# A change to a kernel

A Trainium2 kernel in Tile. Each change is traced through the code before it is run; then its result is given, and at the end why.

## The inputs

From the reference program:

~~~python
kernel_name = 'mk_seq_preln_d1_jaxref_r4_86b858'
def setup_inputs(seed: int=0):
    np.random.seed(seed)
    _w = jnp.asarray
    def _L0_attn_setup():
        import math
        import jax, jax.numpy as jnp
        import numpy as np
        N_EMBD = 256
        N_HEAD = 16
        HEAD_DIM = N_EMBD // N_HEAD
        def alibi_slopes(n_heads):
            start = 2.0 ** (-2.0 ** (-(math.log2(n_heads) - 3)))
            return np.array([start * start ** i for i in range(n_heads)], dtype=np.float32)
        key = jax.random.key(seed)
        k1, k2, k3 = jax.random.split(key, 3)
        B, T, C = (2, 512, N_EMBD)
        x = jax.random.normal(k1, (B, T, C), dtype=jnp.float32)
        w_attn = jax.random.normal(k2, (3 * C, C), dtype=jnp.float32) * (1.0 / math.sqrt(C))
        w_proj = jax.random.normal(k3, (C, C), dtype=jnp.float32) * (1.0 / math.sqrt(C))
        return {'x': x, 'w_attn': w_attn, 'w_proj': w_proj}
    _L0_attn_in = _L0_attn_setup()
    def _L0_ffn_setup():
        import jax, jax.numpy as jnp
        import numpy as np
        H = 16
        E = 8
        EPS = 1e-05
        def _layernorm(x, g, b):
            mu = jnp.mean(x, axis=-1, keepdims=True)
            var = jnp.mean(jnp.square(x - mu), axis=-1, keepdims=True)
            return (x - mu) * jax.lax.rsqrt(var + EPS) * g + b
        key = jax.random.key(seed)
        T, B, C = (256, 8, 256)
        ks = jax.random.split(key, 12)
        s = 0.02
        return {'x': jax.random.normal(ks[0], (T, B, C), jnp.float32), 'in_proj_w': jax.random.normal(ks[1], (3 * C, C), jnp.float32) * s, 'in_proj_b': jnp.zeros((3 * C,), jnp.float32), 'out_w': jax.random.normal(ks[2], (C, C), jnp.float32) * s, 'out_b': jnp.zeros((C,), jnp.float32), 'ln1_g': jnp.ones((C,), jnp.float32), 'ln1_b': jnp.zeros((C,), jnp.float32), 'router_w': jax.random.normal(ks[3], (E, C), jnp.float32) * s, 'router_b': jnp.zeros((E,), jnp.float32), 'w1': jax.random.normal(ks[4], (E, C, C), jnp.float32) * s, 'b1': jnp.zeros((E, C), jnp.float32), 'w2': jax.random.normal(ks[5], (E, C, C), jnp.float32) * s, 'b2': jnp.zeros((E, C), jnp.float32), 'ln2_g': jnp.ones((C,), jnp.float32), 'ln2_b': jnp.zeros((C,), jnp.float32)}
    _L0_ffn_in = _L0_ffn_setup()
    _d = {'L0_attn_x': _L0_attn_in['x'], 'L0_attn_w_attn': _L0_attn_in['w_attn'], 'L0_attn_w_proj': _L0_attn_in['w_proj'], 'L0_ffn_in_proj_w': _L0_ffn_in['in_proj_w'], 'L0_ffn_in_proj_b': _L0_ffn_in['in_proj_b'], 'L0_ffn_out_w': _L0_ffn_in['out_w'], 'L0_ffn_out_b': _L0_ffn_in['out_b'], 'L0_ffn_ln1_g': _L0_ffn_in['ln1_g'], 'L0_ffn_ln1_b': _L0_ffn_in['ln1_b'], 'L0_ffn_router_w': _L0_ffn_in['router_w'], 'L0_ffn_router_b': _L0_ffn_in['router_b'], 'L0_ffn_w1': _L0_ffn_in['w1'], 'L0_ffn_b1': _L0_ffn_in['b1'], 'L0_ffn_w2': _L0_ffn_in['w2'], 'L0_ffn_b2': _L0_ffn_in['b2'], 'L0_ffn_ln2_g': _L0_ffn_in['ln2_g'], 'L0_ffn_ln2_b': _L0_ffn_in['ln2_b']}
    _x0 = _d['L0_attn_x']
    _d['L0_attn_x'] = jax.random.normal(jax.random.fold_in(jax.random.key(seed), 1), (4, 1024, 256), dtype=_x0.dtype)
    del _x0
    return _d
~~~

## The kernel

This version passes the check below. Parts that the changes do not touch are left out, as marked.

~~~python
import math
from contextlib import ExitStack
import concourse.bass as bass
import concourse.tile as tile
from concourse import mybir
# ... lines 6 to 11 stand in the diff
AX = mybir.AxisListType
PSUM = bass.MemoryType.PSUM
P = 128
B, T, C = 4, 1024, 256
H, D, E = 16, 16, 8
S = 32
G = H // 4
NT = T // P
CC = C // P
QC = 512
EPS = 1e-5
W = 256
PC = W // P
NC = T // W
VD = D + 1
VS = (H - 1) * VD + S + 1
FIRST = (0, 1, 2, 3, 4, 5)
N_COLUMNS = NT * B
N_FIRST = -(-(len(FIRST) * B * P - (E - 1) * (P - 1)) // P)
N_TILES = N_COLUMNS + E - 2
# ... lines 32 to 36 left out
N_PROBS = 7
TURNED = 2
EARLY = 0
N_OWN = 4
N_GIVEN = 18
N_W1 = 3
# ... lines 43 to 55 stand in the diff
def general_layer(ctx: ExitStack, tc: tile.TileContext, x, wq, wk, wv, wp, w_in, w_out, w_r,
               w1, b1, w2, b2, rows, consts, pick, out):
    nc = tc.nc
    pool = lambda name, bufs, **k: tc.tile_pool(name=name, bufs=bufs, **k)
    keep = ctx.enter_context(pool("keep", 1))
    small = ctx.enter_context(pool("small", 4))
    con = keep.tile([P, N_CONST], F32, tag="con", name="con")
    xs = [keep.tile([P, NT, C], F32, tag=f"x{b}", name=f"x{b}") for b in range(B)]
    x_in = lambda b: x[b].rearrange("(n p) c -> p n c", p=P)
    half = NT // 2
    nc.sync.dma_start(xs[0][:, :half], x_in(0)[:, :half])
    nc.scalar.dma_start(con, consts)
    nc.sync.dma_start(xs[0][:, half:], x_in(0)[:, half:])
    first = ExitStack()
    pad = first.enter_context(pool("pad", 1))
    def load(name, src, shape, engine=nc.sync, into=keep):
        t = into.tile(shape, F32, tag=name, name=name)
        engine.dma_start(t, src)
        return t
    wq_sb = load("wq", wq, [P, CC, G * P], nc.scalar, pad)
    wk_sb = load("wk", wk, [P, CC, G * P], nc.scalar, pad)
    wv_sb = load("wv", wv, [P, CC, C], nc.scalar, pad)
    for b in range(1, B):
        nc.sync.dma_start(xs[b], x_in(b))
    wp_sb = load("wp", wp, [P, CC, C], into=pad)
# ... lines 81 to 86 left out
    row_sb = load("rows", rows.partition_broadcast(P), [P, N_ROWS])
    ident = con[:, IDENT:IDENT + P]
    bf = keep.tile([P, 3 * P], BF16, tag="bf", name="bf")
# ... lines 90 to 96 left out
    def row(at, n=C):
# ... lines 98 to 119 left out
    with first as part:
# ... lines 121 to 126 left out
        values, lowest = [], []
# ... lines 128 to 163 left out
        def largest(b, g):
            name = f"{b}_{g}"
            xt = turned[b]
            qt = heads.tile([P, T], F32, tag="q", name=f"q_{name}")
            kt = heads.tile([P, T], F32, tag="k", name=f"k_{name}")
# ... lines 169 to 190 left out
            for i in range(NT):
                for c in range(i // half + 1):
                    own = c == i // half
                    width = (i % half + 1) * P if own else QC
                    for pair in range(2):
                        ps = ps_s.tile([P, 2, QC], F32, tag="s", name=f"sq_{name}")
# ... lines 197 to 227 left out
        def attend(b, g, ys):
            qt, kt = ready.pop((b, g))
            vt = values[b % 2]
            name = f"{b}_{g}"
            for c in range(T // QC):
# ... lines 233 to 242 left out
                for kb in range(n_k):
                    own = kb >= half * c
                    off = (kb - half * c) * P if own else 0
                    for pair in range(2):
                        ps = ps_s.tile([P, 2, QC], F32, tag="s", name=f"sk_{name}")
# ... lines 248 to 259 left out
                        waiting.append((kb, off, pair, pt))
# ... lines 261 to 317 left out
    with ExitStack() as part:
# ... lines 319 to 333 left out
        def front(i):
# ... lines 335 to 352 left out
            for t in range(B):
                pr = act.tile([P, B, C], F32, tag="pr", name=f"pr_{i}_{t}")
# ... lines 355 to 369 left out
            for t in range(B):
                pr = act.tile([P, B, C], F32, tag="pr", name=f"pv_{i}_{t}")
# ... lines 372 to 414 left out
            before = act.tile([P, B, E, E], F32, tag="before", name=f"before_{i}", bufs=1)
            equal = act.tile([P, B, E, E], F32, tag="equal", name=f"equal_{i}", bufs=1)
            other = key.unsqueeze(2).to_broadcast([P, B, E, E])
            own = key.unsqueeze(3).to_broadcast([P, B, E, E])
# ... lines 419 to 427 left out
            iota = wide(con[:, IOTA:IOTA + E])
# ... lines 429 to 491 left out
        for _ in front(0):
# ... lines 493 to 501 left out
def fast_layer(ctx: ExitStack, tc: tile.TileContext, odd, x, wq, wk, wv, wp, w_in, w_out, w_r,
# ... lines 503 to 505 left out
    keep = ctx.enter_context(pool("keep", 1))
    small = ctx.enter_context(pool("small", 4))
    dram = ctx.enter_context(pool("dram", 1, space=bass.MemoryType.DRAM))
    xpool = ctx.enter_context(pool("xpool", X_BUFS))
    fact = ctx.enter_context(pool("fact", 1))
# ... lines 511 to 514 left out
    pad = attention.enter_context(pool("pad", 1))
# ... lines 516 to 519 left out
    def const(name, shape, dtype=F32, into=keep):
        return into.tile(shape, dtype, tag=name, name=name)
    def load(name, src, shape, engine=nc.sync, into=keep):
        t = const(name, shape, into=into)
        engine.dma_start(t, src)
# ... lines 525 to 527 left out
    batches = [(c, b) for c in range(NC) for b in range(B)]
    units = [(n, 0, PC if n < (NC - 1) * B else 1) for n in range(NC * B)]
    units += [(n, i, 1) for i in range(1, PC) for n in range((NC - 1) * B, NC * B)]
    last_unit = len(units) - 1
    xs = {}
    def load_x(n):
        c, b = batches[n]
        t = xpool.tile([P, PC, C], F32, tag="x", name=f"x_{c}_{b}")
        nc.sync.dma_start(
            t, x[b].rearrange("(n p) c -> p n c", p=P)[:, PC * c:PC * (c + 1)]
        )
        xs[c, b] = t
    low_con = load("low_con", consts[:, SLOPES:], [P, N_CONST - SLOPES], nc.scalar)
    con = lambda at, n=1: low_con[:, at - SLOPES:at - SLOPES + n]
    load_x(0)
    ident = load("ident", consts[:, IDENT:IDENT + P], [P, P], nc.scalar)
    slotted = fact.tile([P, 2, CC, G * P], F32, tag="qkv", name="slotted")
    nc.sync.dma_start(slotted[:, 0], wq)
    nc.scalar.dma_start(slotted[:, 1], wk)
# ... lines 547 to 559 stand in the diff
    w_out_sb = const("w_out", [P, CC, C + E])
    nc.sync.dma_start(w_out_sb[:, :, :C], w_out)
    w_r_sb = load("w_r", w_r, [P, CC, E])
    columns = const("columns", [P, 4, CC])
    for k, at in enumerate((G1, B1, B_OUT, B_IN + 2 * C)):
        nc.sync.dma_start(columns[:, k], rows[at:at + C].rearrange("(c p) -> p c", p=P))
    row_sb = load("rows", rows[G1:].partition_broadcast(P), [P, N_ROWS - G1])
    def row(at, n=C):
        return row_sb[:, at - G1:at - G1 + n]
    def wide(a):
        return a.unsqueeze(1).to_broadcast([P, B] + list(a.shape)[1:])
    minus_half = const("minus_half", [P, 1])
    nc.vector.memset(minus_half, -0.5)
# ... lines 573 to 585 stand in the diff
    nc.vector.tensor_single_scalar(number_i, number_i, S - 1, op=ALU.bitwise_and)
    number = const("number", [P, 1])
# ... lines 588 to 623 stand in the diff
            for kind, shape in (("stats", [6]), ("mv", [2]), ("rstd", []))
        ]
    def norm_one(tiles, i, src):
        stats, mv, _ = tiles
        nc.vector.bn_stats(stats[:, i], src)
        nc.vector.bn_aggr(mv[:, i], stats[:, i])
    def norm_end(tiles, n):
        _, mv, rstd = tiles
        nc.vector.tensor_scalar(rstd[:, :n], mv[:, :n, 1], EPS, None, ALU.add)
        return mv, rstd
    def norm_stats(src, n, name, tag=""):
        tiles = norm_tiles(name, tag)
        for i in range(n):
            norm_one(tiles, i, src(i))
        return norm_end(tiles, n)
    def norm_root(rstd, n):
        nc.gpsimd.tensor_tensor(
            rstd[:, :n], rstd[:, :n], minus_half.to_broadcast([P, n]), ALU.pow
        )
    def norm_apply(dst, src, n, mv, rstd, name, scalar=False):
# ... lines 644 to 648 left out
        for i in range(n):
            if scalar:
                nc.scalar.activation(
                    dst(i), src(i), AF.Identity, bias=shift[:, i:i + 1], scale=rstd[:, i:i + 1]
                )
            else:
# ... lines 655 to 661 stand in the diff
            dram.tile(shape + [size * P], F32, tag=f"{name}_{u}", name=f"{name}_{u}")
            for u, (n, i, size) in enumerate(units)
        ]
        for name, shape in (("y", [G, P]), ("r", [H]))
    )
    all_sums = const("sums", [P, B * NT * H])
    sums, at = [], 0
    for n, i, size in units:
        sums.append(all_sums[:, at:at + size * H])
        at += size * H
    wqk = const("wqk", [P, 2, CC, C], into=pad)
    held = {}
    def x_norm(n, stage):
        c, b = batches[n]
        src = lambda i: xs[c, b][:, i]
        if stage == 0:
            held["norm", n] = norm_stats(src, PC, f"x_{n}", "_x")
        elif stage == 1:
            norm_root(held["norm", n][1], PC)
        else:
            xn = act.tile([P, PC, C], F32, tag="xn", name=f"xn_{n}")
            norm_apply(lambda i: xn[:, i], src, PC, *held.pop(("norm", n)), f"x_{n}")
            held["xn", n] = xn
    def turn(n):
        xn = held.pop(("xn", n))
        xt = act.tile([P, CC, W], F32, tag="xt", name=f"xt_{n}", bufs=2)
        pm = bank(f"xtp_{n}")
        for cc in range(CC):
            for i in range(PC):
                nc.tensor.transpose(
                    pm[:, cc * W + i * P:cc * W + (i + 1) * P],
                    xn[:, i, cc * P:(cc + 1) * P], ident,
                )
        nc.scalar.copy(xt.rearrange("p c w -> p (c w)"), pm)
        held["xt", n] = xt
    def project_qk(n, half):
        c, b = batches[n]
        xt = held["xt", n]
        pm = bank(f"qkp_{n}_{half}")
        for k in range(2):
            for cc in range(CC):
                nc.tensor.matmul(
# ... lines 704 to 719 stand in the diff
        pm = bank(f"vp_{n}")
        for i in range(PC):
            for cc in range(CC):
                nc.tensor.matmul(
                    pm[:, i * C:(i + 1) * C], xt[:, cc, i * P:(i + 1) * P], wv_sb[:, cc],
# ... lines 725 to 733 stand in the diff
        n, i, _ = units[u]
        c, b = batches[n]
        known = NT if i else PC * c
        if known:
            nc.sync.dma_start(values[b % 2][:, :known], v_of[b][:, :known])
# ... lines 739 to 755 stand in the diff
        some = QC // (size * P)
        return [
            (kb, max(0, kb - first) * P)
            for kb in range(some * r, min(some * (r + 1), first + size))
        ]
    def n_rounds(u):
        n, i, size = units[u]
        return -(-(batches[n][0] * PC + i + size) // (QC // (size * P)))
# ... lines 764 to 782 stand in the diff
            pt = probs.tile([P, 2, QC], F32, tag="p", name=f"p_{name}_{pair}")
            nc.scalar.activation(
                pt[:, :, :width], ps[pair][:, :, :width], AF.Exp, scale=1.0 / math.sqrt(D)
            )
            pts.append(pt)
        if own:
            for pt in pts:
                blocks = pt.rearrange("p j (n q) -> p j n q", q=W)[:, :, :, 0:P]
                if size == 1:
                    blocks = pt[:, :, width - P:width].unsqueeze(2)
                nc.gpsimd.affine_select(
                    blocks, blocks, pattern=[[0, 2], [0, size], [1, P]],
                    compare_op=ALU.is_ge, fill=0.0, base=0, channel_multiplier=-1,
                )
        return pts
    def weigh(u, g, r, pts):
        n, i, size = units[u]
        c, b = batches[n]
        vt = values[b % 2]
        own = r == n_rounds(u) - 1
        last = u == last_unit
        if r == 0 and g % 2 == 0:
            held["pv"] = ps_v.tile([P, 2, W], F32, tag="v", name=f"pv_{u}_{g}")
        elif r == 0 and last:
            held["pv"] = bank(f"pv_{u}_{g}").rearrange("p (g w) -> p g w", w=W)
        pv = held["pv"][:, g % 2, :size * P]
        at_p = 0
        for k, (kb, off) in enumerate(blocks_of(u, r)):
            to = at_p + size * P - off
            for h in range(4):
                at = (4 * g + h) * VD
                nc.tensor.matmul(
                    pv[h * S:(h + 1) * S, off:], vt[:, kb, at:at + S],
                    pts[h // 2][:, h % 2, at_p:to],
# ... lines 817 to 821 left out
        if not last or g % 2 == 0:
            held["yt", g // 2] = ends.tile([P, 2, W], F32, tag="yt", name=f"yt_{u}_{g}", bufs=2)
# ... lines 824 to 839 left out
    def invert(u):
        width = units[u][2] * H
# ... lines 842 to 846 left out
    def load_y(u):
        width = units[u][2] * P
# ... lines 849 to 852 left out
        some = P // D
# ... lines 854 to 863 left out
    def add_attended(u, pm):
        n, i, size = units[u]
        at = xs[batches[n]][:, i:i + size].rearrange("p n c -> p (n c)")
        nc.vector.tensor_tensor(at, at, pm[:, :size * C], ALU.add)
    def project(u):
        yc, _ = held.pop(("y", u))
        pm = bank(f"op_{u}")
# ... lines 871 to 880 left out
        at = slice(j * S, (j + 1) * S)
        nc.gpsimd.tensor_copy(slot_sum[at, at], at_row[at].to_broadcast([S, S]))
    def load_slotted():
        held["wp"] = []
        for pair in range(G // 2):
            w = xpool.tile([P, 2, C], F32, tag="x", name=f"wp_slots{pair}")
            nc.gpsimd.memset(w, 0.0)
            for j in range(4):
                nc.sync.dma_start(
                    w[j * S:j * S + D],
                    wp[:, pair].rearrange("(g j d) c -> j d g c", g=2, d=D)[j],
                )
            held["wp"].append(w)
    def normalise(g):
        if g % 2 == 0:
            held["yn", g // 2] = ends.tile([P, 2, W], F32, tag="su", name=f"yn_{g}", bufs=2)
        yt, yn = (held[k, g // 2][:, g % 2, :P] for k in ("yt", "yn"))
        pm = bank(f"sum_{g}")[:, :P]
        nc.tensor.matmul(pm, slot_sum, yt, start=True, stop=True)
        nc.vector.reciprocal(yn, pm)
        nc.vector.tensor_tensor(yn, yn, yt, ALU.mult)
    def project_slots():
        pm = bank(f"op_{last_unit}")
        for g in range(G):
            nc.tensor.matmul(
                pm[:, :C], held["yn", g // 2][:, g % 2, :P], held["wp"][g // 2][:, g % 2],
                start=g == 0, stop=g == G - 1,
            )
        add_attended(last_unit, pm)
    def numbered(name, shape, pattern, up=0, base=0, dtype=F32, into=keep):
        n = const(name + "_i", shape, I32, into)
        nc.gpsimd.iota(n, pattern=pattern, base=base, channel_multiplier=up)
        if dtype is I32:
            return n
        t = const(name, shape, dtype, into)
        nc.vector.tensor_copy(t, n)
        return t
    lower = const("lower", [P, P], BF16)
    ones_bf = const("ones_bf", [P, P], BF16)
    one_e = const("one_e", [P, E])
    b_bf = [const(f"b{k}_bf", [P, C], BF16) for k in (1, 2)]
# ... lines 922 to 929 stand in the diff
        nc.vector.memset(one_e, 1.0)
        for t in b_bf + [in_bf, out_bf]:
            nc.vector.memset(t, 0.0)
        for t in given:
            nc.gpsimd.memset(t, 0.0)
    class Routing:
        def __init__(self):
            self.placed = 0
        def prepare(self):
            self.so_far = const("so_far", [P, E], BF16)
            nc.vector.memset(self.so_far, 0.0)
            self.rows_of = dram.tile([N_COLUMNS * P, 2 * C], F32, tag="rows", name="rows")
            self.numbers = numbered("numbers", [P, N_TILES], [[1, N_TILES]])
            self.firsts = numbered("firsts", [P, len(FIRST) * B], [[P, len(FIRST) * B]])
            self.row_of = numbered("row_of", [P, N_COLUMNS], [[1, N_COLUMNS]])
            self.expert, self.rank = (
                const(name, [P, NT, B]) for name in ("expert", "rank")
            )
            self.by_128, self.left, self.tile_of, self.late = (
                const(name, [P, N_COLUMNS]) for name in ("by_128", "left", "tile_of", "late")
            )
            self.own = const("own", [P, N_COLUMNS, E])
            self.at_place = const("at_place", [P, len(FIRST) * B, P], BF16)
        def split(self, lo, hi):
            flat = self.rank.rearrange("p k t -> p (k t)")[:, lo:hi]
            whole = keep.tile([P, hi - lo], I32, tag="whole", name=f"whole{lo}")
            nc.vector.tensor_copy(whole, flat)
            nc.vector.tensor_single_scalar(whole, whole, 7, op=ALU.logical_shift_right)
            by = self.by_128[:, lo:hi]
            nc.vector.tensor_copy(by, whole)
            nc.vector.scalar_tensor_tensor(
                self.left[:, lo:hi], by, -float(P), flat, ALU.mult, ALU.add
            )
        def spread_first(self, lo, hi):
            self.split(lo, hi)
            self.spread(self.at_place[:, lo:hi], lo, hi)
        def spread(self, at_place, lo, hi):
            nc.vector.tensor_tensor(
                at_place, places.unsqueeze(1).to_broadcast([P, hi - lo, P]),
                self.left[:, lo:hi].unsqueeze(2).to_broadcast([P, hi - lo, P]), ALU.is_equal,
            )
        def found_first(self, lo, hi):
            own = self.own[:, lo:hi]
            nc.vector.tensor_tensor(
                own, con(IOTA, E).unsqueeze(1).to_broadcast([P, hi - lo, E]),
                self.expert.rearrange("p k t -> p (k t)")[:, lo:hi].unsqueeze(2).to_broadcast(
                    [P, hi - lo, E]
                ), ALU.is_equal,
            )
        def count_first(self):
            pm = bank("counts")
            nc.tensor.matmul(pm[:, :E], ones_bf, self.so_far, start=True, stop=True)
# ... lines 982 to 988 stand in the diff
            )
            tiles = const("tiles0", [P, E])
            nc.vector.tensor_reduce(tiles, full, AX.X, ALU.add)
            return tiles
        def count_all(self, hot):
            self.all = bank("counts_all")[:, :E]
            for k, of_one in enumerate([self.so_far] + [hot[:, t] for t in range(B)]):
                nc.tensor.matmul(self.all, ones_bf, of_one, start=k == 0, stop=k == B)
        def looked_up(self, dst, own, of_expert, name):
            n = own.shape[1]
            told = keep.tile([P, N_COLUMNS, E], F32, tag="looked", name=name)[:, :n]
            nc.vector.tensor_tensor(
                told, own, of_expert.unsqueeze(1).to_broadcast([P, n, E]), ALU.mult
            )
# ... lines 1003 to 1009 stand in the diff
            )
            whose = const(name, [P, n])
            nc.vector.tensor_reduce(whose, past, AX.X, ALU.add)
            return whose
        def tabulate_first(self):
# ... lines 1015 to 1018 left out
            before = const("before0", [P, E])
            nc.vector.tensor_tensor(before, self.until, self.tiles, ALU.subtract)
            yield "E", 2.2
            n = len(FIRST) * B
            tile_of, late_, by = (a[:, :n] for a in (self.tile_of, self.late, self.by_128))
            self.found_first(0, n)
            own = self.own[:, :n]
            self.looked_up(late_, own, self.tiles, "full_of")
            nc.vector.tensor_tensor(late_, by, late_, ALU.is_ge)
            yield "E", 2.2
            self.looked_up(tile_of, own, before, "before_of")
            nc.vector.tensor_tensor(tile_of, tile_of, by, ALU.add)
            nowhere = const("nowhere", [P, n])
            nc.vector.scalar_tensor_tensor(
                nowhere, late_, float(N_TILES), tile_of, ALU.mult, ALU.add
            )
            yield from self.tabulate(
                0, 0, N_FIRST, nowhere, self.past(0, N_TILES, self.until, "whose0")
            )
        def prepare_rest(self, stage):
            n = len(FIRST) * B
            if stage == 0:
                tile_of, late_ = self.tile_of[:, :n], self.late[:, :n]
# ... lines 1042 to 1054 left out
        def tabulate_rest(self):
            lo, hi = N_COLUMNS - B, N_COLUMNS
# ... lines 1057 to 1062 left out
            rest = const("rest", [P, E])
# ... lines 1064 to 1067 left out
            before = const("before1", [P, E])
# ... lines 1069 to 1078 left out
            def whose():
                both = self.past(N_FIRST, N_TILES, until, "whose1")
# ... lines 1081 to 1089 left out
        def tabulate(self, n, first, end, tile_of, whose):
# ... lines 1091 to 1142 left out
            rows_, out_rows = (table(name, [P, n_tiles], I32) for name in ("rows_", "out_rows"))
# ... lines 1144 to 1179 left out
    def prepare_biases(stage):
        if stage == 0:
            b1_rows = fact.tile([E, C], F32, tag="equal", name="b1_rows")
# ... lines 1183 to 1186 left out
            b2_rows = fact.tile([E, C], F32, tag="before", name="b2_rows")
# ... lines 1188 to 1198 left out
        src, three = held["biases"][stage - 1]
        if three is out_bf:
            nc.vector.tensor_tensor(src, src, router["passed"][0:1, :C], ALU.add)
        n, width = src.shape
        rest = fact.tile([n, width], F32, tag="pr", name="rest", bufs=2)
# ... lines 1204 to 1251 left out
        pm = bank("router")
# ... lines 1253 to 1273 left out
    def front(i, fact, more, last):
# ... lines 1275 to 1338 left out
        for t in range(B):
# ... lines 1340 to 1342 left out
            pr = fact.tile([P, B, C], F32, tag="pr", name=f"pr_{i}_{t}", bufs=2)
# ... lines 1344 to 1354 left out
        nc.scalar.activation(sc, sc, AF.Exp, scale=1.0 / math.sqrt(D))
# ... lines 1356 to 1362 left out
        def weighted(t):
            pr = fact.tile([P, B, C], F32, tag="pr", name=f"pv_{i}_{t}", bufs=2)
# ... lines 1365 to 1371 left out
        if last:
# ... lines 1373 to 1385 left out
            for t in range(B):
# ... lines 1387 to 1389 left out
                pr = weighted(t)
# ... lines 1391 to 1393 left out
        else:
            ctx_ = fact.tile([P, B, C], F32, tag="ctx", name=f"ctx_{i}")
            for t in range(B):
                yield "E", 2.3
                pr = weighted(t)
# ... lines 1399 to 1443 left out
        nc.vector.tensor_tensor(key, key, wide(router["rest"]), ALU.add)
# ... lines 1445 to 1448 left out
        before = fact.tile([P, B, E, E], F32, tag="before", name=f"before_{i}")
        equal = fact.tile([P, B, E, E], F32, tag="equal", name=f"equal_{i}")
        their = key.unsqueeze(2).to_broadcast([P, B, E, E])
        own = key.unsqueeze(3).to_broadcast([P, B, E, E])
# ... lines 1453 to 1462 left out
        iota = wide(con(IOTA, E))
# ... lines 1464 to 1476 left out
        pm = bank(f"place_{i}")
# ... lines 1478 to 1502 left out
    late = {}
    class Tile:
# ... lines 1505 to 1542 left out
        def stages(self):
            work, ps, j, name = late["work"], late["ps"], self.j, self.name
# ... lines 1545 to 1573 left out
            if late["n_oe"] % 2 == 0:
                if late["wide"] and late["n_oe"] % 4:
                    late["oe"] = bank(f"oe_{name}").rearrange("p (k c) -> p k c", c=C)
                else:
                    late["oe"] = ps.tile([P, 2, C], F32, tag="o", name=f"oe_{name}", bufs=3)
# ... lines 1579 to 1589 left out
    def finish_tiles(two):
        n, name = len(two), two[0].name
        for t in two:
            if not t.by_product:
                own = t.hx[:, :C]
# ... lines 1595 to 1681 left out
    queue, running = [], []
    slot = [0]
# ... lines 1684 to 1726 left out
    for u in range(len(units)):
        begins.append(begins[-1] + G * n_rounds(u) // 2)
    of_E, of_D = {}, {}
    def at_E(k, what):
        of_E.setdefault(k, []).append(what)
    def at_D(k, cost, what):
        of_D.setdefault(k, []).append((cost, what))
    def slots_of(n, half):
        return lambda: [fill_slots(n, 2 * half + k) for k in range(2)]
    for u, (n, i, size) in enumerate(units):
# ... lines 1737 to 1739 left out
        if u == n:
            if n > 2:
                at_E(2 * begins[n - 3], lambda n=n: to_load.append(n))
            for k in range(3):
                at_E(2 * q - 7 + k, lambda n=n, k=k: x_norm(n, k))
# ... lines 1745 to 1748 left out
        if u > 1:
            at_E(2 * q + 1, lambda u=u: load_values(u))
        if u < last_unit:
            for at, what in ((3, load_sums), (5, invert), (6, load_y), (9, divide)):
                at_E(2 * e + at, lambda u=u, what=what: what(u))
            at_D(e + 5, 0.9 * size, lambda u=u: project(u))
        if b == B - 1 and u < last_unit:
            at_E(2 * e + 11, lambda c=c, i=i, size=size: queue.extend(
                front(PC * c + i + k, fact, 1, False) for k in range(size)
            ))
# ... lines 1759 to 1772 stand in the diff
            copy(
                wqk[:, k].rearrange("p c (h d) -> p (c h) d", d=D),
# ... lines 1775 to 1786 stand in the diff
    at_E(6, part.prepare)
    for k, at in enumerate((-6, 12, 13, 14, 23)):
        at_E(at, lambda k=k: prepare_biases(k))
    at_D(9, 1.0, lambda: prepare_router(0))
    at_D(10, 1.5, lambda: prepare_router(1))
    at_D(11, 1.2, lambda: prepare_router(2))
# ... lines 1793 to 1802 left out
        for _, what in todo:
            what()
        return take_D(sum(cost for cost, _ in todo))
# ... lines 1806 to 1809 left out
    rounds = [
        (u, g, r) for u in range(len(units)) for g in range(G) for r in range(n_rounds(u))
    ]
    waiting, to_fill = [], []
# ... lines 1814 to 1854 left out
        for lo, hi in ((1, 3), (3, 5), (5, E)):
# ... lines 1856 to 1865 left out
    for _ in range(N_OWN):
# ... lines 1867 to 1882 left out
    late["at_place"] = ends.tile([P, 2 * B, P], BF16, tag="su", name="at_places", bufs=2)
# ... lines 1884 to 1897 left out
        on, kind, end = engine_of[it.kind[0]], it.kind, at + it.cost
# ... lines 1899 to 1912 left out
        at = tile_begin()
        for on, cost in TILE:
# ... lines 1915 to 1919 left out
        for at, what in list(of_late):
# ... lines 1921 to 1923 left out
        at, _, it = min((begin(it) + FIRST_BY * n, n, it) for n, it in enumerate(threads))
# ... lines 1925 to 1930 left out
    for _ in range(HELD_BACK // 2):
        tile_step(False)
    for _ in part.tabulate_rest():
# ... lines 1934 to 1936 left out
    for _ in range(2):
# ... lines 1938 to 1960 left out
def _constants():
# ... lines 1962 to 1965 left out
    con = np.zeros((P, N_CONST), np.float32)
# ... lines 1967 to 1980 left out
def kernel(**inputs):
# ... lines 1982 to 1992 left out
    con, pick = _constants()
# ... lines 1994 to 2016 left out
        nc.dram_tensor(k, v.shape, mybir.dt.from_np(v.dtype), kind="ExternalInput").ap()
# ... lines 2018 to 2024 left out
~~~

## The check

Each version is built for the chip and then run in the instruction-level simulator with its race detector on. The run must end, and the outputs must be finite and agree with the reference within bounds. A version can fail by a data race, a semaphore race, a deadlock, NaN or inf, wrong values, a read of memory that it has not written, or a refusal by the build. The simulator fills memory that was never written with NaN and refuses most reads of bytes that still belong to an earlier tile. Tile gives a tile its slot at its first write; tiles of one tag take their slots in the order in which the code first writes them, while other ready work may be reordered; a deadlock over slots is found when the kernel is built. The race detector takes semaphore waits and drains, with what follows from them, as order. Queue order serves between TensorE's matmuls and transposes, except in the row-tile case below; on another engine it does not order a compute instruction's write after an earlier compute instruction's read, whatever the distance. It also counts as data races, when nothing orders them, two engines on one PSUM bank and 32-partition quadrant, reads included; two matmuls from different row tiles of one tiling mode into one bank and quadrant; and two Pool instructions in which different Q7 cores both read or both write the same 16 partitions, the cores being counted from each operand's start partition. A wait on an engine's compute instruction covers its earlier compute instructions. Most reads of SBUF or PSUM bytes last written under another tensor's name are refused, padding included.

## Change 1, to the kernel above

~~~diff
--- before.py
+++ after.py
@@ -6,6 +6,7 @@
 from concourse._compat import with_exitstack
 F32 = mybir.dt.float32
 BF16 = mybir.dt.bfloat16
+F32R = mybir.dt.float32r
 I32 = mybir.dt.int32
 AF = mybir.ActivationFunctionType
 ALU = mybir.AluOpType
@@ -43,13 +44,14 @@
 HELD_BACK = 5
 TILE = (("PE", 2.6), ("DVE", 1.7), ("ACT", 1.9), ("POOL", 2.3))
 TILE_HALF, LAG, COPIED, FIRST_BY, W1_THERE, LOAD_W2 = 1.3, 0.2, 1.0, 0.1, 22.0, 10.0
-KQ_BUFS = 2
 D_SLOT, E_SLOT, E_LATE = 5.6, 2.5, 3.6
 EXP_ZERO = -126 * math.log(2.0)
 IDENT, MASK_Q, MASK_K, K_ROWS, SLOPES, Q_ROW, IOTA, EARLIER = (
     0, P, 2 * P, 3 * P, 3 * P + T, 3 * P + T + G, 3 * P + T + G + 1, 3 * P + T + G + 1 + E,
 )
 N_CONST = EARLIER + E * E
+BIASED = 2
+N_BIAS = 9 + NT
 B_IN, B_OUT, G1, B1, G2, B2, RB = 0, 3 * C, 4 * C, 5 * C, 6 * C, 7 * C, 8 * C
 N_ROWS = 8 * C + E
 @with_exitstack
@@ -547,13 +549,20 @@
     wv_sb = load("wv", wv, [P, CC, C], into=pad)
     load_x(1)
     load_x(2)
-    q_by = const("q_by", [P, G])
-    nc.vector.memset(q_by, 0.0)
+    slope = const("slope", [P, BIASED])
     for j in range(4):
-        r = j * S + D
-        nc.scalar.dma_start(q_by[r + 1:r + 2], consts[r:r + 1, SLOPES:SLOPES + G])
+        nc.scalar.dma_start(
+            slope[j * S:(j + 1) * S],
+            consts[j * S + D, SLOPES:SLOPES + BIASED].partition_broadcast(S),
+        )
     mask = fact.tile([P, P], F32, tag="sc", name="mask")
     nc.scalar.dma_start(mask, consts[:, MASK_Q:MASK_Q + P])
+    flat_slope = const("flat_slope", [P, 4, G - BIASED])
+    for j in range(4):
+        nc.scalar.dma_start(
+            flat_slope[:, j],
+            consts[j * S + D, SLOPES + BIASED:SLOPES + G].partition_broadcast(P),
+        )
     wp_sb = load("wp", wp, [P, CC, C], into=ends)
     w_in_sb = const("w_in", [P, CC, 3 * C + E])
     nc.sync.dma_start(w_in_sb[:, :, :3 * C], w_in)
@@ -573,13 +582,18 @@
     at_row = con(Q_ROW)
     number_i = const("number_i", [P, 1], I32)
     nc.gpsimd.iota(number_i, pattern=[[0, 1]], base=0, channel_multiplier=1)
-    pos = fact.tile([P, T], F32, tag="pr", name="pos", bufs=2)
-    nc.gpsimd.iota(
-        pos, pattern=[[1, T]], base=-T // 2, channel_multiplier=0,
-        allow_small_or_imprecise_dtypes=True,
-    )
-    q_pos = const("q_pos", [P, W], into=pad)
-    nc.gpsimd.tensor_copy(q_pos, pos[:, :W])
+    def counted(name, shape, pattern, base=0, up=0, into=keep):
+        t = const(name, shape, into=into)
+        nc.gpsimd.iota(
+            t, pattern=pattern, base=base, channel_multiplier=up,
+            allow_small_or_imprecise_dtypes=True,
+        )
+        return t
+    bias_row = counted("bias_row", [P, N_BIAS], [[1, N_BIAS]])
+    places = counted("places", [P, P], [[1, P]])
+    block_at = counted("block_at", [P, NT], [[P, NT]], base=-T // 2)
+    q_pos = counted("q_pos", [P, W], [[1, W]], base=-T // 2, into=pad)
+    row_no = counted("row_no", [P, 1], [[0, 1]], up=1)
     values = [const(f"v{n}", [P, NT, VS], into=pad) for n in range(2)]
     own_e_i = const("own_e_i", [P, 1], I32)
     nc.vector.tensor_single_scalar(own_e_i, number_i, E - 1, op=ALU.bitwise_and)
@@ -588,36 +602,87 @@
     nc.vector.tensor_copy(number, number_i)
     own_e = const("own_e", [P, 1])
     nc.vector.tensor_copy(own_e, own_e_i)
-    is_one = const("is_one", [P, 1])
-    nc.vector.tensor_scalar(is_one, number, float(D + 1), None, ALU.is_equal)
-    at_block = const("at_block", [P, NT])
+    is_row = const("is_row", [P, N_BIAS])
+    nc.vector.tensor_tensor(is_row, number.to_broadcast([P, N_BIAS]), bias_row, ALU.is_equal)
+    at_block = is_row[:, 9:N_BIAS]
     steep = const("steep", [P, NT])
-    for i in range(NT):
-        nc.vector.tensor_scalar(at_block[:, i:i + 1], number, float(D + 2 + i), None, ALU.is_equal)
     nc.vector.tensor_scalar(steep, at_block, STEEP, None, ALU.mult)
-    other = const("other", [P, 1])
-    k_by = const("k_by", [P, G])
-    nc.vector.tensor_scalar(other, at_row, 4.0, None, ALU.mult)
-    nc.vector.tensor_scalar(k_by, con(SLOPES, G), other, None, ALU.mult)
-    nc.vector.tensor_scalar(other, at_row, -1.0, 1.0, ALU.mult, ALU.add)
-    slots = [const(f"slots{g}", [P, W + T], into=pad) for g in range(G)]
-    def key_rows(g, lo, hi, engine):
-        engine.tensor_scalar(
-            slots[g][:, W + lo:W + hi], pos[:, lo:hi], k_by[:, g:g + 1], is_one, ALU.mult, ALU.add
-        )
-        if g == 0:
-            for i in range(lo // P, hi // P):
-                late = slots[g][:, W + i * P + P // 2:W + (i + 1) * P]
-                engine.tensor_scalar(late, late, at_block[:, i:i + 1], None, ALU.add)
+    in_third = const("in_third", [P, 3])
+    nc.vector.tensor_reduce(
+        in_third, is_row[:, :9].rearrange("p (a k) -> p a k", k=3), AX.X, ALU.add
+    )
+    of_piece = const("of_piece", [P, 3])
+    nc.vector.tensor_tensor(of_piece, is_row[:, 0:3], is_row[:, 3:6], ALU.add)
+    taken_off = const("taken_off", [P, 2])
+    nc.vector.tensor_scalar(taken_off[:, 1:], is_row[:, 8:9], -1.0, None, ALU.mult)
+    nc.vector.tensor_tensor(taken_off[:, :1], taken_off[:, 1:], is_row[:, 7:8], ALU.subtract)
+    slope_rest, slope_row, minus_slope = (
+        const(name, [P, BIASED]) for name in ("slope_rest", "slope_row", "minus_slope")
+    )
+    slope_piece = const("slope_piece", [P, BIASED], BF16)
+    key_bias = const("key_bias", [P, NT, P], BF16, into=pad)
+    query_bias = [const(f"query_bias{g}", [P, W], BF16, into=pad) for g in range(BIASED)]
+    slots = [const(f"slots{g}", [P, 2 * W + T], F32R, into=pad) for g in range(G)]
+    def slope_rows():
+        nc.vector.tensor_scalar(slope_rest, slope, 4.0, None, ALU.mult)
+        nc.vector.tensor_scalar(minus_slope, slope, -4.0, None, ALU.mult)
+        for k in range(3):
+            nc.vector.tensor_copy(slope_piece, slope_rest)
+            if k == 0:
+                nc.vector.tensor_scalar(
+                    slope_row, slope_piece, of_piece[:, 0:1], None, ALU.mult
+                )
+            else:
+                nc.vector.scalar_tensor_tensor(
+                    slope_row, slope_piece, of_piece[:, k:k + 1], slope_row, ALU.mult, ALU.add
+                )
+            if k < 2:
+                nc.vector.tensor_tensor(slope_rest, slope_rest, slope_piece, ALU.subtract)
+    block_row = const("block_row", [P, NT])
+    nc.vector.tensor_scalar(
+        block_row, block_at, in_third[:, 0:1], in_third[:, 2:3], ALU.mult, ALU.add
+    )
+    def key_rows(lo, hi):
+        some = key_bias[:, lo:hi]
+        nc.vector.scalar_tensor_tensor(
+            some, places.unsqueeze(1).to_broadcast([P, hi - lo, P]), in_third[:, 1:2],
+            block_row[:, lo:hi].unsqueeze(2).to_broadcast([P, hi - lo, P]), ALU.mult, ALU.add,
+        )
+        late = some[:, :, P // 2:]
+        nc.vector.tensor_tensor(
+            late, late, at_block[:, lo:hi].unsqueeze(2).to_broadcast([P, hi - lo, P // 2]),
+            ALU.add,
+        )
     def query_rows(c, g):
-        qt = slots[g][:, :W]
-        nc.vector.tensor_scalar(qt, q_pos, float(c * W), other, ALU.add, ALU.mult)
-        nc.vector.tensor_scalar(qt, qt, at_row, q_by[:, g:g + 1], ALU.add, ALU.mult)
+        rest = fact.tile([P, W], F32, tag="pr", name=f"bias_rest_{c}_{g}", bufs=2)
+        piece = fact.tile([P, W], BF16, tag="pr", name=f"bias_piece_{c}_{g}", bufs=2)
+        nc.vector.tensor_scalar(
+            rest, q_pos, float(c * W), minus_slope[:, g:g + 1], ALU.add, ALU.mult
+        )
+        for k in range(2):
+            nc.vector.tensor_copy(piece, rest)
+            nc.vector.scalar_tensor_tensor(
+                rest, piece, taken_off[:, k:k + 1], rest, ALU.mult, ALU.add
+            )
+        qt = query_bias[g]
+        nc.vector.tensor_scalar(
+            qt, rest, in_third[:, 2:3], slope_row[:, g:g + 1], ALU.mult, ALU.add
+        )
         if g == 0:
             for n in range(PC):
                 early = qt[:, n * P:n * P + P // 2]
                 i = PC * c + n
                 nc.vector.tensor_scalar(early, early, steep[:, i:i + 1], None, ALU.add)
+    decay = const("decay", [P, NT, G - BIASED, 4], into=pad)
+    def make_decay():
+        at = counted("decay_at", [P, NT], [[P, NT]], base=-T // 2, up=1)
+        nc.vector.tensor_tensor(
+            decay, at.unsqueeze(2).unsqueeze(3).to_broadcast([P, NT, G - BIASED, 4]),
+            flat_slope.rearrange("p j g -> p g j").unsqueeze(1).to_broadcast(
+                [P, NT, G - BIASED, 4]
+            ), ALU.mult,
+        )
+        nc.scalar.activation(decay, decay, AF.Exp)
     def norm_tiles(name, tag=""):
         return [
             small.tile([P, B] + shape, F32, tag=kind + tag, name=f"{kind}_{name}")
@@ -655,7 +720,10 @@
                 nc.vector.tensor_scalar(
                     dst(i), src(i), mv[:, i, 0:1], rstd[:, i:i + 1], ALU.subtract, ALU.mult
                 )
-    k_of = [dram.tile([C, W + T], F32, tag=f"k_{b}", name=f"k_{b}") for b in range(B)]
+    k_of = [dram.tile([2 * C, T], F32, tag=f"k_{b}", name=f"k_{b}") for b in range(B)]
+    q_of = [
+        dram.tile([C, 2 * W], F32, tag=f"q_{n}", name=f"q_{n}") for n in range(NC * B)
+    ]
     v_of = [dram.tile([P, NT, VS], F32, tag=f"v_{b}", name=f"v_{b}") for b in range(B)]
     y_of, r_of = (
         [
@@ -704,16 +772,18 @@
                     pm[:, k * W:(k + 1) * W], wqk[:, k, cc, half * P:(half + 1) * P],
                     xt[:, cc], start=cc == 0, stop=cc == CC - 1,
                 )
-        kq = act.tile([P, 2, W], F32, tag=f"kq{half}", name=f"kq_{n}_{half}", bufs=KQ_BUFS)
-        nc.vector.tensor_copy(kq.rearrange("p k w -> p (k w)"), pm)
-        rows_ = slice(half * P, (half + 1) * P)
-        if c == 0:
-            held["kq", n, half] = kq
-            nc.sync.dma_start(k_of[b][rows_, :2 * W], kq.rearrange("p k w -> p (k w)"))
-        else:
-            own = k_of[b][rows_, :W]
-            both = bass.AP(own.tensor, own.offset, [own.ap[0], ((c + 1) * W, 2), (1, W)])
-            nc.sync.dma_start(both, kq)
+        kq = act.tile([P, 2, 2, W], F32R, tag="kq", name=f"kq_{n}_{half}")
+        both = pm.rearrange("p (k w) -> p k w", w=W)
+        nc.vector.tensor_copy(kq[:, :, 0], both)
+        nc.vector.tensor_tensor(kq[:, :, 1], both, kq[:, :, 0].bitcast(F32), ALU.subtract)
+        raw = kq.bitcast(F32)
+        nc.sync.dma_start(
+            q_of[n][half * P:(half + 1) * P].rearrange("r (l w) -> r l w", w=W), raw[:, 0]
+        )
+        at = slice(half * H // 2, (half + 1) * H // 2)
+        to = k_of[b].rearrange("(h l d) t -> h d l t", l=2, d=D)
+        for l in range(2):
+            nc.sync.dma_start(to[at, :, l, c * W:(c + 1) * W], raw[:, 1, l])
     def value(n):
         c, b = batches[n]
         xt, vt = held.pop(("xt", n)), values[b % 2]
@@ -725,9 +795,15 @@
                     start=cc == 0, stop=cc == CC - 1,
                 )
         own = vt[:, PC * c:PC * (c + 1)]
-        nc.scalar.copy(
-            own[:, :, 0:H * VD].rearrange("p n (h d) -> p n h d", d=VD)[:, :, :, 0:D],
-            pm.rearrange("p (n h d) -> p n h d", n=PC, d=D),
+        to = own[:, :, 0:H * VD].rearrange("p n (h d) -> p n h d", d=VD)[:, :, :, 0:D]
+        made = pm.rearrange("p (n h d) -> p n h d", n=PC, d=D)
+        some = 4 * BIASED
+        nc.scalar.copy(to[:, :, :some], made[:, :, :some])
+        nc.vector.tensor_tensor(
+            to[:, :, some:], made[:, :, some:],
+            decay[:, PC * c:PC * (c + 1)].rearrange("p n g j -> p n (g j)").unsqueeze(
+                3
+            ).to_broadcast([P, PC, H - some, D]), ALU.mult,
         )
         (nc.sync if c else nc.scalar).dma_start(v_of[b][:, PC * c:PC * (c + 1)], own)
     def load_values(u):
@@ -739,17 +815,23 @@
     def fill_slots(u, g):
         n, i, _ = units[u]
         c, b = batches[n]
-        if b == 0 and c and i == 0:
+        if b == 0 and c and i == 0 and g < BIASED:
             query_rows(c, g)
-        for j in range(4):
-            at, row_ = slice(j * S, j * S + D), (4 * g + j) * D
-            n_cols = W + (c + 1) * W
-            src = k_of[b][row_:row_ + D, :n_cols]
-            if c == 0:
-                row_ = (4 * (g % 2) + j) * D
-                src = held["kq", n, g // 2][row_:row_ + D].rearrange("p k w -> p (k w)")
-            queue = nc.scalar if u == 0 and j % 2 else nc.sync
-            queue.dma_start(slots[g][at, :n_cols], src)
+        to, width = slots[g].bitcast(F32), units[u][2] * P
+        from_q = q_of[n].rearrange("(h d) (l w) -> h d l w", d=D, w=W)[
+            4 * g:4 * g + 4, :, :, i * P:i * P + width
+        ]
+        queue = nc.scalar if u == 0 else nc.sync
+        for half in range(2):
+            for j in range(4):
+                at = j * S + half * D
+                queue.dma_start(
+                    to[at:at + D, :2 * W].rearrange("p (l w) -> p l w", w=W)[:, :, :width],
+                    from_q[j],
+                )
+        nc.sync.dma_start(
+            to[:, 2 * W:2 * W + (c + 1) * W], k_of[b][g * P:(g + 1) * P, :(c + 1) * W]
+        )
     def blocks_of(u, r):
         n, i, size = units[u]
         first = batches[n][0] * PC + i
@@ -764,19 +846,25 @@
     def score(u, g, r):
         n, i, size = units[u]
         name = f"{u}_{g}_{r}"
-        kt = slots[g][:, W:]
-        qt = slots[g][:, i * P:(i + size) * P]
+        kt = slots[g][:, 2 * W:]
+        parts = [slots[g][:, l * W:l * W + size * P] for l in range(2)]
         own = r == n_rounds(u) - 1
         ps = [ps_s.tile([P, 2, QC], F32, tag="s", name=f"sk_{name}_{k}") for k in range(2)]
         width = 0
         for kb, off in blocks_of(u, r):
             to = width + size * P - off
-            for h in range(4):
-                rows_ = slice(h * S, (h + 1) * S)
-                nc.tensor.matmul(
-                    ps[h // 2][:, h % 2, width:to],
-                    kt[rows_, kb * P:(kb + 1) * P], qt[rows_, off:], start=True, stop=True,
-                )
+            made = [(kt[:, kb * P:(kb + 1) * P], qt[:, off:]) for qt in parts]
+            if g < BIASED:
+                made.insert(
+                    0, (key_bias[:, kb], query_bias[g][:, i * P + off:(i + size) * P])
+                )
+            for k, (of_k, of_q) in enumerate(made):
+                for h in range(4):
+                    rows_ = slice(h * S, (h + 1) * S)
+                    nc.tensor.matmul(
+                        ps[h // 2][:, h % 2, width:to], of_k[rows_], of_q[rows_],
+                        start=k == 0, stop=k == len(made) - 1,
+                    )
             width = to
         pts = []
         for pair in range(2):
@@ -922,8 +1010,6 @@
     in_bf = const("in_bf", [P, C], BF16)
     out_bf = const("out_bf", [P, C + E], BF16)
     given = [const(f"given{n}", [P, 2 * C]) for n in range(EARLY)]
-    row_no = numbered("row_no", [P, 1], [[0, 1]], up=1)
-    places = numbered("places", [P, P], [[1, P]])
     def prepare():
         nc.vector.tensor_scalar(lower, mask, -1.0, None, ALU.is_lt)
         nc.vector.memset(ones_bf, 1.0)
@@ -982,7 +1068,7 @@
             count = keep.tile([P, E], F32, tag="count", name="count")
             nc.vector.tensor_scalar(count, pm[:, :E], float(P - 1), None, ALU.subtract)
             some = len(FIRST) * B
-            full = keep.tile([P, E, some], F32, tag="full", name="full")
+            full = keep.tile([P, E, some], F32, tag="looked", name="full")
             nc.vector.tensor_tensor(
                 full, count.unsqueeze(2).to_broadcast([P, E, some]),
                 self.firsts.unsqueeze(1).to_broadcast([P, E, some]), ALU.is_gt,
@@ -1003,7 +1089,7 @@
             nc.vector.tensor_reduce(dst, told, AX.X, ALU.add)
         def past(self, lo, hi, until, name):
             n = hi - lo
-            past = keep.tile([P, N_TILES, E], F32, tag="past", name="past_" + name)[:, :n]
+            past = keep.tile([P, N_TILES, E], F32, tag="looked", name="past_" + name)[:, :n]
             nc.vector.tensor_tensor(
                 past, self.numbers[:, lo:hi].unsqueeze(2).to_broadcast([P, n, E]),
                 until.unsqueeze(1).to_broadcast([P, n, E]), ALU.is_ge,
@@ -1759,14 +1845,17 @@
     at_E(2 * begins[last_unit] + 1, load_slotted)
     for g in range(2):
         at_D(begins[last_unit] + 2 + g, 0.5, lambda g=g: normalise(g))
-    def more_rows():
-        nc.vector.tensor_scalar(q_by, q_by, -4.0, at_row, ALU.mult, ALU.add)
-        for g in range(G):
-            query_rows(0, g)
+    def first_rows():
+        slope_rows()
+        query_rows(0, 0)
+        key_rows(0, PC)
+        query_rows(0, 1)
     def clear_values(v):
         nc.gpsimd.memset(v, 0.0)
-        nc.gpsimd.memset(
-            v[:, :, 0:H * VD].rearrange("p n (h d) -> p n h d", d=VD)[:, :, :, D:VD], 1.0
+        ones = v[:, :, 0:H * VD].rearrange("p n (h d) -> p n h d", d=VD)[:, :, :, D]
+        nc.gpsimd.memset(ones[:, :, :4 * BIASED], 1.0)
+        nc.gpsimd.tensor_copy(
+            ones[:, :, 4 * BIASED:], decay.rearrange("p n g j -> p n (g j)")
         )
     def compact_weights():
         for k, copy in enumerate((nc.scalar.copy, nc.gpsimd.tensor_copy)):
@@ -1775,12 +1864,11 @@
                 slotted[:, k].rearrange("p c (h s) -> p (c h) s", s=S)[:, :, :D],
             )
     for k in range(2):
-        at_E(-7 + 3 * k, lambda k=k: clear_values(values[k]))
+        at_E(-6 + 2 * k, lambda k=k: clear_values(values[k]))
     at_E(-9, compact_weights)
-    at_E(-8, more_rows)
-    for g in range(G):
-        at_E(-8, lambda g=g: key_rows(g, 0, W, nc.vector if g else nc.gpsimd))
-        at_E(1 + g, lambda g=g: key_rows(g, W, T, nc.vector if g else nc.gpsimd))
+    at_E(-8, first_rows)
+    at_E(-7, make_decay)
+    at_E(1, lambda: key_rows(PC, NT))
     at_E(-5, lambda: [fill_slots(0, g) for g in range(2)])
     at_E(-3, lambda: [fill_slots(0, g) for g in range(2, G)])
     at_E(4, prepare)
~~~

### Trace

1. Hunks in order.
 - `F32R` added. `KQ_BUFS` dropped; `BIASED = 2` and `N_BIAS = 9 + NT` = 17 added.
 - `q_by` goes; `slope` [128,2] and `flat_slope` [128,4,2] are loaded by DMA.
 - `pos` goes; `counted` makes `bias_row`, `places`, `block_at`, `q_pos`, `row_no`.
 - Bias rows move out of `slots` into bf16 `key_bias` [128,8,128] and `query_bias[0..1]` [128,256]. `slots[g]` becomes F32R [128,1536]. `decay` [128,8,2,4] is new.
 - `k_of` becomes [512,1024]; `q_of[n]` [256,512] is new.
 - `kq` holds a rounded part and a remainder. `value` splits its PSUM evacuation. `fill_slots` reads only DRAM. `score` accumulates two or three matmuls per block.
 - `full` and `past` move to tag `looked`. The startup schedule changes.

2. Does every row of `slope` have a writer? For j=0..3 the targets are rows 0–31, 32–63, 64–95, 96–127, each from `consts[j * S + D, ...]`: rows 16, 48, 80, 112, the constants the old code loaded. `flat_slope[:, j]` runs over j=0..3 on all 128 partitions. Both are complete.

3. Row masks. `number` is the partition modulo 32, so `is_row[:, k]` marks row k of each 32-row strip; the last is 16, inside 32. `in_third` marks rows 0–2, 3–5, 6–8. `of_piece[:,k]` marks rows k and 3+k. `taken_off[:,1]` is -1 on row 8, and `taken_off[:,0]` is -1 on rows 7 and 8.

4. Is the bias the old one? Key rows 0–2 hold 128·i−512, rows 3–5 hold 0..127, rows 6–8 hold 1. All these integers are exact in bf16. Query rows 0–2 and 3–5 hold three bf16 pieces of 4·slope. Query rows 6, 7, 8 start from −4·slope·qpos: row 6 keeps the first piece, row 7 loses it in trip k=0, row 8 loses the second piece too in k=1. The product is 4·slope·(kpos−qpos); the Exp scale of 1/4 makes it slope·(kpos−qpos).
 - The steep mask: `late` adds 1 on row 9+i for keys 64..127 of block i; `early` adds `steep[:, i]` on that row for queries 0..63. Those pairs are all in the future and are zeroed afterwards. Rows 17–31 compute to zero and are written. The arithmetic closes.

5. Slot use: `rest` and `piece` share tag `pr` with two buffers. In one call both are live, one slot each. The next call's two tiles need the prior `rest` and `piece` released by their last readers, at the latest the `qt` write, which needs nothing later. Interleaved `front` work could hold a slot across a yield, but its printed readers need nothing from `query_rows`. No cycle is visible; most of lines 1344–1371 are left out.

6. Can `query_bias[g]` be overwritten too early in code order? `query_rows` stands in `fill_slots` when b=0, c>0, i=0: u=4, 8, 12. The same call overwrites `slots[g]`, so both need the same place after the previous unit's scores of g. Units 16–19 have c=3 and keep the c=3 row; their slice is `i * P + off:(i + size) * P` = 128..256. Tile orders the overwrite behind the earlier reads.

7. `project_qk`: `kq[:, :, 0]` is the rounded PSUM value and `kq[:, :, 1]` the remainder; one PSUM input, one SBUF input, both legal on VectorE. For half=1, q goes to rows 128–255 of `q_of[n]`, [128,2,256] on both sides. For k the destination is `to[at, :, l, ...]`, [8,16,256], from [128,256]: 32768 elements on each side, in the same row order, but of different rank. Does the build accept that? Nothing printed settles it; the source steps partitions in dim 0 only, so the data would be right. It remains a residual.

8. `fill_slots` at u=0, g=0: j=0, half=0 writes rows 0–15, half=1 rows 16–31, last j=3 reaches 127. Both halves receive q (main in columns 0–255, remainder in 256–511). The key read is `k_of[0][0:128, :256]`; head h occupies rows 32h..32h+31, main part first. At u=16, `width` is 128 and `from_q` starts at column 128; `score` reads columns l·256..l·256+128, exactly the written ones. At c=3 keys cover 1024 columns. Do the DRAM writes precede? For c == 0 the old code took `held["kq", n, g // 2]` here, so that half's projection had already been emitted; the tiles are from a Tile pool, so that round trip is ordered.

9. `score`: ps[0] and ps[1] have two 2 KiB banks each, so h=0..3 write four different banks, one row tile per bank. For g=0 the order is bias, q main, q remainder, with `start` at k=0 only. Would a start on the next kb destroy an open sum? The previous block's three matmuls into that bank are issued first (k and h lie inside the kb loop), so its group is finished; the Trainium skill's PSUM page says only written bits, not data, are cleared. Queue order serves within one row tile.

10. Is an F32R operand legal when its bytes came by DMA through `bitcast(F32)`? The values were rounded by VectorE writing F32R, and the DMA moves bits. The Trainium skill's DMA page says a float32r destination always casts and casts need the GpSimd queue; the bitcast avoids that on `nc.sync` and `nc.scalar`. Whether the builder demands a rounding producer is not stated. It remains a residual.

11. `value`: ScalarE and VectorE both read `pm`, one bank, all quadrants. Is it a collision? Both reads are of one tile, and Tile serializes a same-bank pair of two engines within a tensor. Closed by that. `some` = 8, so the vector part is [128,2,8,16] against decay [128,2,8] broadcast, heads 8–15 in order (g,j).

12. Range of `decay`: head 8 has slope 2^-4.5 ≈ 0.044, times 512 ≈ 22.6, so exp lies within about e^±23. The ones column carries the same factor, so normalisation cancels the missing query bias. Neighbour columns in the 32-wide slice stay finite. `clear_values` now covers every block, and decay does not depend on the batch.

13. Startup order: `make_decay` at −7, clears at −6 and −4, fills at −5 and −3. Could `value(0)` be emitted before the clear at −6? It pops `xt` after both projections; its slot is in lines 1745–1748, left out. No printed line puts it earlier.

14. Tag `looked`: `full` is 192 elements, `told` up to 256, `past` up to 304. Each is written, then reduced in the same call with no yield between; one slot suffices. `places` and `row_no` are now written before all users.

15. Space: slots grow 4096 bytes, biases 3072, `decay` 256; the double counted tiles and `past`/`full` shrink. `kq` depends on the buffers of `act`, left out. No total can be formed.

16. Weighing: values, bank order and slot reuse close. The riskiest new access is the shared evacuation of `pm` in `value`, closed by Tile's same-bank serialization. What remains is a build refusal over float32r producers, the rank of the k DMA, or space. A pass is the likelier forecast.

Verdict before the run: it passes the check (chance of passing: 70 in 100).

### Result

The version passed the check.

## Why change 1 passed

A near version deadlocked:

~~~text
DeadlockException: Deadlock detected!
Tile bias_piece_1_0_1240 (needed by I-1242, InstTensorCopy from kernel.py::663) is waiting for a slot of tag 'before' of pool 'fact' (bufs=1); all of that tag's slots are held by b2_rows_335.
If the tiles on a line above must be live at the same time, raise bufs= for their tag or give some of them another tag.
  line 2109, in kernel: with tile.TileContext(nc) as tc:
~~~

From that version to this one:

~~~diff
--- before.py
+++ after.py
@@ -655,6 +655,6 @@
         )
     def query_rows(c, g):
-        rest = fact.tile([P, W], F32, tag="equal", name=f"bias_rest_{c}_{g}")
-        piece = fact.tile([P, W], BF16, tag="before", name=f"bias_piece_{c}_{g}")
+        rest = fact.tile([P, W], F32, tag="pr", name=f"bias_rest_{c}_{g}", bufs=2)
+        piece = fact.tile([P, W], BF16, tag="pr", name=f"bias_piece_{c}_{g}", bufs=2)
         nc.vector.tensor_scalar(
             rest, q_pos, float(c * W), minus_slope[:, g:g + 1], ALU.add, ALU.mult
~~~

The place that could most easily have broken is the scratch of `query_rows`. It runs at startup and again from `fill_slots` at u=4, 8 and 12 (`if b == 0 and c and i == 0 and g < BIASED`), amid work that uses the same pool `fact`.

The line that keeps it right is `tag="pr", ... bufs=2` on `rest` and `piece`. One call needs two slots. The printed `pr` users include `prepare_biases`' `rest` and `front`'s `pr`, and no printed line shows a long-lived tile there.

The near version put `piece` in tag `before`, one slot. `prepare_biases` stage 0 puts `b2_rows` there, at E slot -6, and later stages at 12, 13, 14 and 23 take their source from `held["biases"]`. The message shows `bias_piece_1_0` (c=1, g=0, so u=4) waiting while `b2_rows` holds the only slot. Startup calls at -8 come before `b2_rows`, so they are not the ones caught. `rest`, in tag `equal`, is not named; likely `b1_rows` was already released.

Why the last reader of `b2_rows` could not go first is not printed. The deciding rule, from the message, is that a tile waits until a slot of its tag is released.

On a chip. No chip run of this version is shown, and a pass in the simulator leaves that open.

The trace in hindsight. Step 5 decided it: it found both scratch tiles in `pr` with two slots and asked who else could hold one. It weighed `front` but not the other printed user, `prepare_biases`' `rest`, nor the bias rows that the near version met.

Recounted: 192, 256 and 304 elements in step 14; 4096, 3072 and 256 bytes in step 15.

Steps 5 and 13 rested partly on left-out lines, and step 15 formed no total. The pass settles for the checker the doubts of steps 7, 10 and 15: the k DMA's rank, the F32R producer and space.

To carry over. When a change gives new scratch tiles an existing tag, list every tile of that tag and how long each lives, and check the later calls, not only the first: a one-slot tag whose holder waits for a later stage can deadlock the build.
